# Cosine-similarity causal attention with MLP position bias and quantised gated FFN

A Trainium2 kernel in raw Bass, and a series of changes to it. Each change is traced through the code, then its result is given.

The kernel gives each engine its own instruction stream and orders the streams with counted semaphores. A start-up part loads weights, runs a small MLP that makes the relative-position table, and projects batch 0. `over_batches` then walks 8 batches of 16 heads, with batch 0 straight, a loop of three trips over two batches each, the last batch, and 15 flush steps. In each step a stage handles the head that lies its own lag behind `s.h`, so scores, exponentials, normalisation, transposes, copies to `pT` and value matmuls of different heads overlap, while the next batch is projected into buffers of the other parity. After the loop the vector engine scales and quantises the activations, the gated feed-forward runs, and the sync queue stores `res`.

## The inputs

The reference program's inputs, by name, type and shape:

~~~text
x: float32 [8, 256, 128]
cond_64: float32 [8, 64]
mask_BxS_bf1: bool [8, 256]
L0_cond_g_norm: float32 [128]
L0_cond_Wq: float32 [128, 1024]
L0_cond_Wkv: float32 [128, 128]
L0_cond_q_scale: float32 [64]
L0_cond_k_scale: float32 [64]
L0_cond_null_attn_bias: float32 [16]
L0_cond_w0: float32 [1, 128]
L0_cond_b0: float32 [128]
L0_cond_g0: float32 [128]
L0_cond_w1: float32 [128, 128]
L0_cond_b1: float32 [128]
L0_cond_g1: float32 [128]
L0_cond_w2: float32 [128, 16]
L0_cond_b2: float32 [16]
L0_cond_Wout: float32 [1024, 128]
L0_cond_g_out: float32 [128]
L0_ffn_clip_x: float32 [1]
L0_ffn_clip_down: float32 [1]
L0_ffn_w_gate: float32 [352, 128]
L0_ffn_w_up: float32 [352, 128]
L0_ffn_w_down: float32 [128, 352]
~~~

## The kernel

This version passes the check below. Parts that the changes do not touch are left out, as marked.

~~~python
from contextlib import ExitStack
import concourse.bass as bass
from concourse import mybir
F32 = mybir.dt.float32
F32R = mybir.dt.float32r
BF16 = mybir.dt.bfloat16
I8 = mybir.dt.int8
I32 = mybir.dt.int32
U8 = mybir.dt.uint8
ALU = mybir.AluOpType
ACT = mybir.ActivationFunctionType
AX = mybir.AxisListType
P = 128
B, N, C = 8, 256, 128
H, D = 16, 64
HP = H // 2
I = 352
IT = -(-I // P)
IL = I - (IT - 1) * P
SCALE = 8.0
EPS = 1e-5
QMAX = 127.0
NEG = -1.0e38
KEYS1 = N + 2
KEYS0 = P + 2
KEYS = KEYS1 + KEYS0
BW = N + 1
TABW = N + P - 1
L_EXP, L_RECIP, L_NORM, L_TRANS, L_EVAC, L_VAL, L_OUT = 1, 2, 2, 5, 6, 8, 9
NULLS = [(par, at, w) for par in range(2) for at, w in ((0, 1), (KEYS1 - 1, 2), (KEYS - 1, 1))]
FLUSH = 15
class Step:
    def __init__(self, b, parity, h, kind="loop"):
        self.b, self.parity, self.h, self.kind = b, parity, h, kind
        self.live = kind != "flush"
        self.next = (b + 1, 1 - parity) if kind in ("loop", "first") else None
        self.prev = (b - 1, 1 - parity) if kind != "first" else None
    def head(self, lag):
        h = self.h - lag
        if h >= 0:
            return (self.b * H + h, self.parity, h) if self.live else None
        return ((self.b - 1) * H + h + H, 1 - self.parity, h + H) if self.kind != "first" else None
    def pair(self, lag):
        h = self.h - lag
        return self.b * HP + h // 2 if h >= 0 else (self.b - 1) * HP + (h + H) // 2
def held(eng, sem, value, passed):
    eng.wait_ge(sem, value)
    eng.sem_inc(passed, 1)
def over_batches(eng, step):
    for h in range(H):
        step(Step(0, 0, h, "first"))
    with eng.Fori(0, (B - 2) // 2) as i:
        for h in range(H):
            step(Step(2 * i + 1, 1, h))
        for h in range(H):
            step(Step(2 * i + 2, 0, h))
    for h in range(H):
        step(Step(B - 1, 1, h, "last"))
    for h in range(FLUSH):
        step(Step(B, 0, h, "flush"))
def build(nc, x, cond, mask, g_norm, Wq, Wkv, q_scale, k_scale, null_bias, w0, b0, g0, w1, b1, g1, w2, b2,
          Wout, g_out, clip_x, clip_down, w_gate, w_up, w_down, out):
    table_dram = nc.dram_tensor("relative_table", [H, TABW], F32, kind="Internal")
    with ExitStack() as ctx:
        def sb(name, shape, dt=F32):
            return ctx.enter_context(nc.sbuf_tensor(name, shape, dt))
        def sem(name):
            return ctx.enter_context(nc.semaphore(name))
# ... lines 69 to 71 left out
        X = sb("X", [P, 2 * B, C])
# ... lines 73 to 164 left out
        bank = [ctx.enter_context(nc.psum_tensor(f"bank{i}", [P, 512], F32)) for i in range(8)]
# ... lines 166 to 195 left out
        dve_passed, pool_passed = sem("dve_passed"), sem("pool_passed")
        x8, scaled, v_ready = sem("x8"), sem("scaled"), sem("v_ready")
        x_dram = x.rearrange("b (t p) c -> p (b t) c", p=P)
        out_dram = out.rearrange("b (t p) c -> p (b t) c", p=P)
        def row(v):
            return v.partition_broadcast(P)
        def col(v):
            return v.rearrange("(p a) -> p a", a=1)
        block = ctx.enter_context(nc.Block())
        @block.sync
        def _(sp):
            sp.dma_start(X[:, 0:2, :], x_dram[:, 0:2, :]).then_inc(ld_x0, 16)
            for dst, src in ((nb[:, :], row(null_bias)), (mask_u[:, :], mask.rearrange("(a b) n -> a (b n)", a=1))):
                sp.dma_start(dst, src).then_inc(ld_rows, 16)
            for dst, src in ((w2s[:, :], w2), (b2c[:, :], col(b2)), (b1b[:, :], row(b1)), (g1b[:, :], row(g1))):
                sp.dma_start(dst, src).then_inc(ld_mlp, 16)
            for dst, src in ((gcol[:, :], col(g_norm)), (wkv[:, :], Wkv), (wq[:, :], Wq),
                             (condk[:, :], row(cond[0])), (qs[:, :], row(q_scale)), (ks[:, :], row(k_scale))):
                sp.dma_start(dst, src).then_inc(ld_proj, 16)
            sp.wait_ge(mlp_v, 11)
            sp.wait_ge(consts, 10)
            sp.dma_start(table_dram.ap(), table[:, :]).then_inc(table_out, 16)
            sp.wait_ge(table_out, 16)
            for k in range(4):
                toeplitz = bass.AP(table_dram, 4 * k * TABW, [[1, P], [TABW, 4], [1, N]])
                sp.dma_start(bias[:, 4 * k:4 * k + 4, 1:BW], toeplitz).then_inc(ld_bias[k], 16)
            for dst, src in ((wrow[:, 0, 0:IT - 1, :], w_gate[0:(IT - 1) * P, :].rearrange("(t p) c -> p t c", p=P)),
                             (wrow[:, 1, 0:IT - 1, :], w_up[0:(IT - 1) * P, :].rearrange("(t p) c -> p t c", p=P)),
                             (wrow[0:IL, 0, IT - 1, :], w_gate[(IT - 1) * P:I, :]),
                             (wrow[0:IL, 1, IT - 1, :], w_up[(IT - 1) * P:I, :]),
                             (wrow[:, 2, :, :].rearrange("p t c -> p (t c)")[:, 0:I], w_down),
                             (clips[:, 0:1], row(clip_x)), (clips[:, 1:2], row(clip_down))):
                sp.dma_start(dst, src).then_inc(ld_ffn, 16)
            for dst, src in ((vcol[0:D, :], col(cond[1])), (vcol[D:P, :], col(cond[1])), (gout[:, :], col(g_out))):
                sp.dma_start(dst, src).then_inc(ld_misc, 16)
            for k in range(4):
                sp.wait_ge(res_ready, k + 1)
                sp.dma_start(out_dram[:, 4 * k:4 * k + 4, :], res[:, 4 * k:4 * k + 4, :]).then_inc(stored, 16)
            sp.wait_ge(stored, 16 * 4)
        @block.gpsimd
        def _(pool):
            pool.memset(ident[:, :], 0.0).then_inc(consts, 1)
            pool.memset(neghalf[:, :], -0.5).then_inc(consts, 1)
            pool.iota(pos_i[:, :], pattern=[[P, 2]], base=0, channel_multiplier=1).then_inc(iota_done, 1)
            pool.wait_ge(consts, 2)
            pool.affine_select(out=ident[:, :], in_=ident[:, :], compare_op=ALU.not_equal, fill=1.0, base=0,
                               pattern=[[-1, P]], channel_multiplier=1).then_inc(consts, 1)
            pool.memset(kz[:, :, :], 0.0).then_inc(consts, 1)
            pool.memset(table[:, 0:P - 1], NEG).then_inc(consts, 1)
            pool.memset(mrow[:, :, :], 0.0).then_inc(consts, 1)
            pool.memset(ones_row[:, :], 0.0).then_inc(consts, 1)
            pool.memset(vnull[:, :, :], 0.0).then_inc(consts, 1)
            pool.memset(wrow[:, 0:2, IT - 1, :], 0.0).then_inc(consts, 1)
            pool.memset(wrow[:, 2, IT - 1, IL:P], 0.0).then_inc(consts, 1)
            def power(src, dst, n, width, before, clamped, done, eps):
                before()
                if eps:
                    pool.tensor_scalar(src, src, EPS, 1.0, ALU.add, ALU.mult).then_inc(clamped, 1)
                else:
                    pool.tensor_scalar(src, src, 1e-24, None, ALU.max).then_inc(clamped, 1)
                pool.wait_ge(clamped, n + 1)
                pool.tensor_tensor(dst, src, neghalf[:, 0:width], ALU.pow).then_inc(done, 1)
            def x_power(n):
                power(mv[:, :, 1], rstd[:, :], n, 2, lambda: held(pool, x_aggr, 2 * (n + 1), pool_passed), x_eps, x_rstd, True)
            def k_power(n):
                power(kn2[:, :], rk[:, :], n, 2, lambda: held(pool, k_n2, 2 * (n + 1), pool_passed), k_clamp, k_rk, False)
            def q_power(c, q):
                power(qn2[:, q, :], rq[:, q, :], c, 8, lambda: held(pool, q_n2, c + 1, pool_passed), q_clamp, q_rq, False)
            def y_power(m):
                power(omv[:, :, 1], ors[:, :], m, 2, lambda: held(pool, y_aggr, 2 * (m + 1), pool_passed), y_eps, y_rstd, True)
            def mlp_power(layer):
                pool.wait_ge(mlp_v, 3 + 4 * layer)
                power(mmv[:, :, 1], mrs[:, :], 2 * layer, 2, lambda: None, mlp_p, mlp_p, True)
# ... lines 269 to 275 left out
            k_power(0)
            pool.wait_ge(ld_rows, 16 * 2)
            pool.tensor_copy(bias[:, :, 0:1], nb[:, :].unsqueeze(2)).then_inc(w_p, 1)
            for q in range(4):
                q_power(q, q)
            def step(s):
                if s.next:
# ... lines 283 to 287 left out
                    if s.h in (3, 6, 9, 12):
                        q_power(4 * n + s.h // 3 - 1, s.h // 3 - 1)
                if s.prev and s.h == 11:
                    y_power(s.prev[0])
                if head := s.head(L_NORM):
                    g, par, h = head
                    held(pool, inverted, g + 1, pool_passed)
                    for t, cols in ((1, slice(0, N + 1)), (0, slice(KEYS1, KEYS1 + P + 1))):
                        pool.tensor_scalar(prob[:, par, h, cols], prob[:, par, h, cols], rrow[:, par, h, t:t + 1],
                                           1.0, ALU.mult, ALU.mult).then_inc(normed, 1)
            over_batches(pool, step)
            for k in range(2):
                pool.wait_ge(f_v, 1 + 4 * k)
                pool.partition_all_reduce(gmax[:, k:k + 1], amax[:, k:k + 1], P,
                                          bass.bass_isa.ReduceOp.absmax).then_inc(f_p, 1)
        @block.scalar
        def _(act):
            for dst, src in ((w0b[:, :], row(w0[0])), (b0b[:, :], row(b0)), (g0b[:, :], row(g0)), (w1s[:, :], w1)):
                act.dma_start(dst, src).then_inc(ld_mlp0, 16)
            def xT_evac(n, par):
                act.wait_ge(xT_done, n + 1)
                act.copy(xT[par][:, :], misc[:, 0:N]).then_inc(xT_ready, 1)
                act.copy(xTr[:, :], misc[:, 0:N][:, ::-1]).then_inc(xT_ready, 1)
            def kv_evac(n):
                act.wait_ge(kv_done, n + 1)
                act.copy(kv[:, :, :], misc[:, N:2 * N].rearrange("p (t c) -> p t c", t=2)).then_inc(kv_ready, 1)
            def v_copy(n, par):
                if not isinstance(n, int) or n > 1:
                    act.wait_ge(o_done, HP * (n - 1))
                act.wait_ge(kv_ready, n + 1)
                act.copy(val[par][:, :, :], kv[:, :, D:2 * D]).then_inc(v_ready, 1)
            def kT_evac_hi(n, par):
                act.wait_ge(kT_done, n + 1)
                keysT = misc[:, :].rearrange("p (a k) -> p a k", a=2)
                act.copy(kTh[par][:, :, 1:N + 1], keysT).then_inc(kT_hi, 1)
                act.copy(kTh[par][:, :, KEYS1 + 1:KEYS1 + P + 1], keysT[:, :, P:N]).then_inc(kT_hi, 1)
            def q_square(c, ps):
                act.wait_ge(q_done, c + 1)
                act.wait_ge(q_n2, c) if not isinstance(c, int) or c > 0 else None
                act.activation(sq[:, :, :], ps[:, :].rearrange("p (h d) -> p h d", d=D), ACT.Square).then_inc(q_sq, 1)
            def qT_evac_hi(c, q, par):
                act.wait_ge(qT_done, c + 1)
                act.copy(qTh[par][:, 4 * (q // 2):4 * (q // 2) + 4, P * (q % 2):P * (q % 2) + P],
                         qT_ps[:, :].rearrange("p (k i) -> p k i", k=4)).then_inc(qT_hi, 1)
            def mlp_silu(layer):
                act.wait_ge(mlp_v, 5 + 4 * layer)
                act.activation(hid[:, :, :], hidn[:, :, :], ACT.Silu).then_inc(mlp_a, 1)
                act.wait_ge(mlp_t, 2 * layer + 1)
                act.copy(hidT[:, :], bank[0][:, 0:N]).then_inc(mlp_a, 1)
# ... lines 337 to 352 left out
            def ffn_weights(h):
                if h in (8, 9, 10):
                    k = h - 8
                    act.wait_ge(w_t, k + 1)
                    act.copy(wT[:, k, :, :], misc[:, 0:IT * P].rearrange("p (t c) -> p t c", t=IT)).then_inc(w_a, 1)
                if h == 11:
                    act.wait_ge(w_t, 5)
                    act.copy(sdrow[:, :], misc[:, 0:C]).then_inc(w_a, 1)
                    act.copy(unull[:, :], misc[0:H, C:2 * C]).then_inc(w_a, 1)
                if h == 12:
                    act.activation(sig[:, :], clips[:, :], ACT.Exp, scale=-1.0).then_inc(w_a, 1)
            def step(s):
                if head := s.head(L_EXP):
                    g, par, h = head
                    for t, cols in ((1, slice(0, N + 1)), (0, slice(KEYS1, KEYS1 + P + 1))):
                        act.wait_ge(scored, 2 * g + (1 if t else 2))
                        act.activation(prob[:, par, h, cols], score[:, h % 4, cols], ACT.Exp, scale=-1.0,
                                       bias=negmax[:, par, h, t:t + 1],
                                       accum_out=rowsum[:, par, h, t:t + 1]).then_inc(exped, 1)
                if head := s.head(L_EVAC):
                    g, par, h = head
                    act.wait_ge(pT_done, g + 1)
                    pair = s.pair(L_EVAC)
                    if not isinstance(pair, int) or pair > 1:
                        act.wait_ge(o_done, pair - 1)
                    act.copy(pT[:, h % 4, :], trans_ps[h % 2][:, 0:3 * P]).then_inc(pT_ready, 1)
                if s.next:
                    n, par = s.next
                    if s.h == 2:
                        xT_evac(n, par)
                    if s.h == 3:
                        kv_evac(n)
                    if s.h == 6:
                        kT_evac_hi(n, par)
                    if s.h == 9:
                        v_copy(n, par)
                    if s.h in (2, 5, 8, 11):
                        q_square(4 * n + s.h // 3, q_ps)
                    if s.h in (5, 8, 11, 14):
                        q = (s.h - 5) // 3
                        qT_evac_hi(4 * n + q, q, par)
                if s.kind == "first":
                    if s.h in (1, 4):
                        qT_evac_hi(2 + s.h // 4, 2 + s.h // 4, 0)
                    ffn_weights(s.h)
                if s.prev and s.h == 9:
                    m, _ = s.prev
                    act.wait_ge(n_done, m + 1)
# ... lines 401 to 416 left out
        def _(pe):
            def xT_make(n):
                pe.wait_ge(x_norm, 2 * (n + 1))
                for t in range(2):
                    last = pe.transpose(misc[:, t * P:t * P + P], xn[:, t, :], ident[:, :])
                last.then_inc(xT_done, 1)
            def kv_make(n):
                pe.wait_ge(xT_ready, 2 * (n + 1))
                for t in range(2):
                    last = pe.matmul(misc[:, N + t * P:N + t * P + P], xTr[:, t * P:t * P + P], wkv[:, :],
                                     start=True, stop=True)
                last.then_inc(kv_done, 1)
            def kT_make(n):
                pe.wait_ge(kz_ready, n + 1)
                for a in range(2):
                    for t in range(2):
                        last = pe.transpose(misc[:, a * N + t * P:a * N + t * P + P], kz[:, t, a * P:a * P + P],
                                            ident[:, :])
                last.then_inc(kT_done, 1)
            def q_make(n, q, par, ps):
                c = 4 * n + q
                if not isinstance(c, int) or c >= 4:
                    pe.wait_ge(q_norm, c)
                pe.wait_ge(xT_ready, 2 * n + 1)
                pe.matmul(ps[:, :], xT[par][:, P * (q % 2):P * (q % 2) + P],
                          wq[:, 512 * (q // 2):512 * (q // 2) + 512], start=True, stop=True).then_inc(q_done, 1)
            def qT_make(c):
                pe.wait_ge(q_norm, c + 1)
                if not isinstance(c, int) or c > 0:
                    pe.wait_ge(qT_lo, c)
                for k in range(4):
                    last = pe.transpose(qT_ps[:, k * P:k * P + P], qn[:, 2 * k:2 * k + 2, :].rearrange("p a d -> p (a d)"),
                                        ident[:, :])
                last.then_inc(qT_done, 1)
            def mlp_turn(layer):
                pe.wait_ge(mlp_a, 2 * layer + 1)
                for t in range(2):
                    last = pe.transpose(bank[0][:, t * P:t * P + P], hid[:, t, :], ident[:, :])
                last.then_inc(mlp_t, 1)
                pe.wait_ge(mlp_a, 2 * layer + 2)
            pe.wait_ge(consts, 3)
            pe.wait_ge(ld_mlp0, 16 * 4)
            mlp_turn(0)
            for t in range(2):
                last = pe.matmul(bank[1][:, t * P:t * P + P], hidT[:, t * P:t * P + P], w1s[:, :], start=True, stop=True)
            last.then_inc(mlp_t, 1)
            xT_make(0)
            pe.wait_ge(proj_ready, 1)
            kv_make(0)
            mlp_turn(1)
            pe.wait_ge(ld_mlp, 16 * 4)
            pe.matmul(bank[1][0:H, 0:N], w2s[:, :], hidT[:, :], start=True, stop=True).then_inc(mlp_t, 1)
            pe.wait_ge(proj_ready, 2)
            q_make(0, 0, 0, q_ps0[0])
            q_make(0, 1, 0, q_ps0[1])
            pe.wait_ge(kv_ready, 1)
            pe.wait_ge(null_v, 2)
            for a in range(2):
                last = pe.transpose(misc[:, a * P:a * P + P], kz[:, 0, a * P:a * P + P], ident[:, :])
            last.then_inc(null_t, 1)
            q_make(0, 2, 0, q_ps0[2])
            pe.wait_ge(null_v, 2 + len(NULLS))
            kT_make(0)
            q_make(0, 3, 0, q_ps0[3])
            for q in range(2):
                qT_make(q)
            pe.wait_ge(mask_ready, 3)
            pe.wait_ge(mlp_v, 11)
            def ffn_weights(h):
                if h in (8, 9, 10):
                    k = h - 8
                    pe.wait_ge(w_v, 5 + k)
                    pe.wait_ge(kT_lo, 4)
                    if k:
                        pe.wait_ge(w_a, k)
                    for t in range(IT):
                        last = pe.matmul(misc[:, t * P:t * P + P], wintb[:, k, t, :], identb[:, :],
                                         start=True, stop=True)
                    last.then_inc(w_t, 1)
                if h == 11:
                    pe.wait_ge(w_a, 3)
                    pe.wait_ge(w_v, 10)
                    pe.matmul(misc[:, 0:C], wrow[:, 2, 0, :], ident[:, :], start=True, stop=True).then_inc(w_t, 1)
                    pe.wait_ge(ld_wout, 16)
                    for k in range(HP):
                        last = pe.matmul(misc[0:H, C:2 * C], vnull[:, k, :], wout[:, k, :], start=k == 0,
                                         stop=k == HP - 1)
                    last.then_inc(w_t, 1)
                if h == 15:
                    pe.wait_ge(w_a, 5)
            def step(s):
                if s.live:
                    g = s.b * H + s.h
                    ps = score_ps[s.h % 2]
                    k, a = s.h // 2, s.h % 2
                    if s.h == 0:
                        pe.wait_ge(kT_lo, 2 * (s.b + 1))
                        pe.wait_ge(qT_lo, 2 if s.kind == "first" else 4 * (s.b + 1))
                    if s.h == HP and s.kind == "first":
                        pe.wait_ge(qT_lo, 4)
                    if not isinstance(g, int) or g > 1:
                        pe.wait_ge(scored, 2 * g - 2)
                    pe.matmul(ps[:, 0:KEYS], ones_row[:, :], mrow[:, s.b, :], start=True, stop=True)
                    for t, c0, c1 in ((1, 0, KEYS1), (0, KEYS1, KEYS)):
                        for qq, kk in ((qTh, kTh), (qTh, kTl), (qTl, kTh)):
                            last = pe.matmul(ps[:, c0:c1], qq[s.parity][:, k, t * P:t * P + P],
                                             kk[s.parity][:, a, c0:c1], start=False, stop=qq is qTl,
                                             skip_group_check=True)
                    last.then_inc(s_done, 1)
                if head := s.head(L_TRANS):
                    g, par, h = head
                    pe.wait_ge(normed, 2 * g + 2)
                    if not isinstance(g, int) or g > 1:
                        pe.wait_ge(pT_ready, g - 1)
                    for k, c0 in enumerate((KEYS1 + 1, P + 1, 1)):
                        last = pe.transpose(trans_ps[h % 2][:, k * P:k * P + P], prob[:, par, h, c0:c0 + P], ident[:, :])
                    last.then_inc(pT_done, 1)
                if s.h % 2 and (head := s.head(L_VAL)):
                    g, par, h = head
                    pe.wait_ge(pT_ready, g + 1)
                    if h == 1:
                        pe.wait_ge(v_ready, (s.b if s.h >= L_VAL else s.b - 1) + 1)
                    pair = s.pair(L_VAL)
                    if not isinstance(pair, int) or pair > 0:
                        pe.wait_ge(oT_ready, pair)
                    for blk, c0, c1, i0 in ((1, 0, N, 0), (0, N, N + P, P)):
                        for a in range(2):
                            last = pe.matmul(val_ps[a * D:a * D + D, i0:N], val[par][:, blk, :],
                                             pT[:, (h - 1 + a) % 4, c0:c1], start=blk == 1, stop=blk == 0,
                                             skip_group_check=True)
                    last.then_inc(o_done, 1)
                if s.kind == "first":
                    if s.h in (1, 3):
                        qT_make(2 + s.h // 2)
                    ffn_weights(s.h)
                if s.next:
                    n, par = s.next
                    if s.h == 2:
                        if not isinstance(n, int):
                            pe.wait_ge(yT_ready, n - 1)
                        xT_make(n)
                    if s.h == 3:
                        kv_make(n)
                    if s.h == 6:
                        kT_make(n)
                    if s.h in (2, 5, 8, 11):
                        q_make(n, s.h // 3, par, q_ps)
                    if s.h in (5, 8, 11, 14):
                        qT_make(4 * n + (s.h - 5) // 3)
                if s.prev:
                    m, par = s.prev
                    if s.h == 9:
                        if s.next:
                            pe.wait_ge(kT_lo, 2 * (s.b + 2))
                        else:
                            pe.wait_ge(yT_ready, m + 1)
                        for t, at in ((0, KEYS1), (1, 0)):
                            last = pe.transpose(misc[0:H, N + t * P:N + t * P + P], prob[:, par, :, at], ident[:, :])
                        last.then_inc(n_done, 1)
                    if s.h == 10:
                        pe.wait_ge(n_ready, m + 1)
                        pe.wait_ge(oT_ready, HP * (m + 1))
                        for t in range(2):
                            for k in range(HP):
# ... lines 581 to 611 left out
        def _(dve):
            def x_stats(n):
                for t in range(2):
                    dve.bn_stats(stat[:, t, :], X[:, 2 * n + t, :]).then_inc(x_stat, 1)
                held(dve, x_stat, 2 * (n + 1), dve_passed)
                for t in range(2):
                    dve.bn_aggr(mv[:, t, :], stat[:, t, :]).then_inc(x_aggr, 1)
            def x_normalise(n):
                dve.wait_ge(x_rstd, n + 1)
                dve.wait_ge(x_aggr, 2 * (n + 1))
                for t in range(2):
                    dve.tensor_scalar(xn[:, t, :], X[:, 2 * n + t, :], mv[:, t, 0:1], rstd[:, t:t + 1],
                                      ALU.subtract, ALU.mult).then_inc(x_norm, 1)
            def k_norm2(n):
                dve.wait_ge(kv_ready, n + 1)
                for t in range(2):
                    dve.tensor_tensor_reduce(ksq[:, t, :], kv[:, t, 0:D], kv[:, t, 0:D], 1.0, 0.0,
                                             ALU.mult, ALU.add, kn2[:, t:t + 1]).then_inc(k_n2, 1)
            def k_scale_out(src, t):
                dst = kz[:, t, :].rearrange("p (a r) -> p a r", r=D)[:, 0::3, :]
                return dve.scalar_tensor_tensor(dst, src.unsqueeze(1).broadcast_to([P, 2, D]), rk[:, t:t + 1],
                                                qks[:, :].unsqueeze(1).broadcast_to([P, 2, D]), ALU.mult, ALU.mult)
            def k_normalise(n):
                dve.wait_ge(k_rk, n + 1)
                for t in range(2):
                    last = k_scale_out(kv[:, t, 0:D], t)
                last.then_inc(kz_ready, 1)
            def kT_evac_lo(n, par):
                dve.wait_ge(kT_hi, 2 * (n + 1))
                keysT = misc[:, :].rearrange("p (a k) -> p a k", a=2)
                for c0, k0, w in ((1, 0, N), (KEYS1 + 1, P, P)):
                    dve.tensor_tensor(kTl[par][:, :, c0:c0 + w], keysT[:, :, k0:k0 + w],
                                      kTh[par][:, :, c0:c0 + w].bitcast(F32), ALU.subtract).then_inc(kT_lo, 1)
            def q_norm2(c, q):
                dve.wait_ge(q_sq, c + 1)
                dve.tensor_reduce(qn2[:, q, :], sq[:, :, :], AX.X, ALU.add).then_inc(q_n2, 1)
            def q_normalise(c, q, ps):
                dve.wait_ge(q_rq, c + 1)
                if not isinstance(c, int) or c > 0:
                    dve.wait_ge(qT_done, c)
                dve.tensor_tensor(qn[:, :, :], ps[:, :].rearrange("p (h d) -> p h d", d=D),
                                  rq[:, q, :].unsqueeze(2).broadcast_to([P, 8, D]), ALU.mult).then_inc(q_norm, 1)
            def qT_evac_lo(c, q, par):
                dve.wait_ge(qT_hi, c + 1)
                dst = (slice(None), slice(4 * (q // 2), 4 * (q // 2) + 4), slice(P * (q % 2), P * (q % 2) + P))
                dve.tensor_tensor(qTl[par][dst], qT_ps[:, :].rearrange("p (k i) -> p k i", k=4),
                                  qTh[par][dst].bitcast(F32), ALU.subtract).then_inc(qT_lo, 1)
            def mlp_norm(k, g):
                layer = k // 4
                dve.wait_ge(mlp_v, k)
                for t in range(2):
                    last = dve.bn_stats(mst[:, t, :], hid[:, t, :])
                last.then_inc(w_v, 1)
                dve.wait_ge(w_v, layer + 1)
                for t in range(2):
                    last = dve.bn_aggr(mmv[:, t, :], mst[:, t, :])
                last.then_inc(mlp_v, 1)
                dve.wait_ge(mlp_p, 2 * layer + 2)
                for t in range(2):
                    last = dve.tensor_scalar(hidn[:, t, :], hid[:, t, :], mmv[:, t, 0:1], mrs[:, t:t + 1],
                                             ALU.subtract, ALU.mult)
                last.then_inc(mlp_v, 1)
                dve.wait_ge(mlp_v, k + 2)
                dve.tensor_tensor(hidn[:, :, :], hidn[:, :, :], g[:, :].unsqueeze(1).broadcast_to([P, 2, C]),
                                  ALU.mult).then_inc(mlp_v, 1)
            dve.wait_ge(iota_done, 1)
            dve.tensor_copy(pos[:, :], pos_i[:, :]).then_inc(mlp_v, 1)
            dve.wait_ge(mlp_v, 1)
            dve.wait_ge(ld_mlp0, 16 * 4)
            for t in range(2):
                last = dve.scalar_tensor_tensor(hid[:, t, :], w0b[:, :], pos[:, t:t + 1], b0b[:, :], ALU.mult, ALU.add)
            last.then_inc(mlp_v, 1)
            mlp_norm(2, g0b)
            dve.wait_ge(ld_rows, 16 * 2)
            dve.wait_ge(consts, 10)
            dve.memset(ones_row[0:1, :], 1.0).then_inc(mask_ready, 1)
            mask_v = mask_u[:, :].rearrange("p (b n) -> p b n", b=B)
            dve.tensor_scalar(mrow[0:1, :, 1:N + 1], mask_v[:, :, ::-1], 1.0, -NEG, ALU.subtract,
                              ALU.mult).then_inc(mask_ready, 1)
            dve.tensor_scalar(mrow[0:1, :, KEYS1 + 1:KEYS1 + P + 1], mask_v[:, :, ::-1][:, :, P:N], 1.0, -NEG,
                              ALU.subtract, ALU.mult).then_inc(mask_ready, 1)
            dve.wait_ge(ld_x0, 16)
            x_stats(0)
            dve.wait_ge(ld_proj, 16 * 6)
            dve.tensor_scalar(wkv[:, :], wkv[:, :], gcol[:, 0:1], None, ALU.mult).then_inc(proj_ready, 1)
            dve.tensor_tensor_reduce(ksq[:, 0, :], condk[:, :], condk[:, :], 1.0, 0.0, ALU.mult, ALU.add,
                                     kn2[:, 0:1]).then_inc(null_v, 1)
            x_normalise(0)
            dve.wait_ge(mlp_t, 2)
            dve.wait_ge(ld_mlp, 16 * 4)
            dve.tensor_tensor(hid[:, :, :], bank[1][:, 0:N].rearrange("p (t c) -> p t c", t=2),
                              b1b[:, :].unsqueeze(1).broadcast_to([P, 2, C]), ALU.add).then_inc(mlp_v, 1)
            mlp_norm(6, g1b)
            dve.tensor_scalar(wq[:, :], wq[:, :], gcol[:, 0:1], None, ALU.mult).then_inc(proj_ready, 1)
            dve.scalar_tensor_tensor(qks[:, :], qs[:, :], SCALE, ks[:, :], ALU.mult, ALU.mult).then_inc(proj_ready, 1)
            dve.wait_ge(consts, 10)
            dve.tensor_copy(identb[:, :], ident[:, :]).then_inc(mlp_v, 1)
            dve.wait_ge(proj_ready, 3)
            dve.wait_ge(null_p, 2)
            k_scale_out(condk[:, :], 0).then_inc(null_v, 1)
            k_norm2(0)
            q_norm2(0, 0)
            dve.wait_ge(mlp_t, 4)
            dve.tensor_scalar(table[:, P - 1:TABW], bank[1][0:H, 0:N], b2c[:, 0:1], None, ALU.add).then_inc(mlp_v, 1)
            dve.wait_ge(null_a, len(NULLS))
            for par, at, w in NULLS:
                dve.tensor_tensor(kTl[par][:, :, at:at + w],
                                  misc[:, 0:2 * P].rearrange("p (a k) -> p a k", a=2)[:, :, 0:w],
                                  kTh[par][:, :, at:at + w].bitcast(F32), ALU.subtract).then_inc(null_v, 1)
            k_normalise(0)
            q_norm2(1, 1)
            kT_evac_lo(0, 0)
            dve.sem_inc(yT_ready, 1)
            q_norm2(2, 2)
            q_normalise(0, 0, q_ps0[0])
            q_norm2(3, 3)
            qT_evac_lo(0, 0, 0)
            q_normalise(1, 1, q_ps0[1])
            qT_evac_lo(1, 1, 0)
            def ffn_weights(h):
                if h == 3:
                    dve.wait_ge(ld_ffn, 16 * 7)
                    dve.tensor_reduce(wmax[:, 0:2, :], wrow[:, 0:2, :, :], AX.X, ALU.max,
                                      apply_absolute_value=True).then_inc(w_v, 1)
                if h == 4:
                    dve.tensor_reduce(wmax[:, 2, 0:1], wrow[:, 2, :, :].rearrange("p t c -> p (t c)"), AX.X, ALU.max,
                                      apply_absolute_value=True).then_inc(w_v, 1)
                    dve.wait_ge(w_v, 4)
                    dve.tensor_copy(wmax[:, 2, 1:IT], wmax[:, 2, 0:1].broadcast_to([P, IT - 1])).then_inc(ffn_w, 1)
                    dve.wait_ge(ffn_w, 1)
                    dve.tensor_scalar(wsc[:, :, :], wmax[:, :, :], 1.0 / QMAX, 1e-30, ALU.mult,
                                      ALU.max).then_inc(ffn_w, 1)
                    dve.wait_ge(ffn_w, 2)
                    dve.reciprocal(winv[:, :, :], wsc[:, :, :]).then_inc(ffn_w, 1)
                if h in (5, 6, 7):
                    k = h - 5
                    dve.wait_ge(ffn_w, 3)
                    dve.tensor_tensor(wint[:, k, :, :], wrow[:, k, :, :],
                                      winv[:, k, :].unsqueeze(2).broadcast_to([P, IT, P]), ALU.mult).then_inc(ffn_w, 1)
                    dve.wait_ge(ffn_w, 4 + k)
                    dve.tensor_copy(wintb[:, k, :, :], wint[:, k, :, :]).then_inc(w_v, 1)
                if h == 8:
                    dve.tensor_copy(wrow[:, 2, 0, :], wsc[:, 2, 0:1].broadcast_to([P, P])).then_inc(w_v, 1)
                    dve.wait_ge(ld_misc, 16 * 3)
                    for a in range(2):
                        dst = vnull[a * D:a * D + D, :, :].rearrange("p k h -> p (k h)")[:, a::H + 2]
                        dve.tensor_copy(dst, vcol[a * D:a * D + D, 0:1].broadcast_to([D, HP])).then_inc(w_v, 1)
                if h == 15:
                    dve.wait_ge(w_a, 6)
                    dve.tensor_scalar(sig[:, :], sig[:, :], 1.0, None, ALU.add).then_inc(ffn_w, 1)
                    dve.wait_ge(ffn_w, 7)
                    dve.reciprocal(sig[:, :], sig[:, :]).then_inc(ffn_w, 1)
            dve.wait_ge(w_p, 1)
            def step(s):
# ... lines 766 to 813 left out
                if s.prev:
# ... lines 815 to 822 left out
                    if s.h == 12:
                        dve.wait_ge(y_rstd, m + 1)
                        for t in range(2):
                            dve.tensor_scalar(yn[:, t, :], misc[:, t * P:t * P + P], omv[:, t, 0:1], ors[:, t:t + 1],
                                              ALU.subtract, ALU.mult).then_inc(y_norm, 1)
                    if s.h == 14:
                        dve.wait_ge(yT_done, m + 1)
# ... lines 830 to 835 left out
            def scales(k):
                dve.wait_ge(f_p, k + 1)
                dve.scalar_tensor_tensor(asc[:, k:k + 1], sig[:, k:k + 1], 1.0 / QMAX, gmax[:, k:k + 1], ALU.mult,
                                         ALU.mult).then_inc(f_v, 1)
                dve.wait_ge(f_v, 2 + 4 * k)
                dve.reciprocal(ainv[:, k:k + 1], asc[:, k:k + 1]).then_inc(f_v, 1)
                dve.wait_ge(f_v, 3 + 4 * k)
            def h_absmax(n):
                k, f = n // IT, n % IT
                dve.wait_ge(h_ready, n + 1)
                dve.tensor_reduce(hmax[:, f, k:k + 1], hT[:, f, 512 * k:512 * k + 512], AX.X, ALU.max,
                                  apply_absolute_value=True).then_inc(hmax_ready, 1)
            dve.wait_ge(y_max, B)
            dve.tensor_reduce(amax[:, 0:1], ymax[:, :], AX.X, ALU.max).then_inc(f_v, 1)
            scales(0)
            dve.tensor_scalar(sgu[:, :, :], wsc[:, 0:2, :], asc[:, 0:1], None, ALU.mult).then_inc(f_v, 1)
            for k in range(4):
                cols = slice(512 * k, 512 * k + 512)
                dve.tensor_scalar(xq[:, cols], yT[:, cols], ainv[:, 0:1], None, ALU.mult).then_inc(x8, 1)
            for k in range(4):
                cols = slice(512 * k, 512 * k + 512)
                dve.wait_ge(x8, k + 1)
                dve.tensor_copy(xqb[:, cols], xq[:, cols]).then_inc(xq_ready, 1)
            for k in range(4):
                for f in range(IT):
                    n = k * IT + f
                    dve.wait_ge(gate_ready, n + 1)
                    dve.scalar_tensor_tensor(hT[:, f, 512 * k:512 * k + 512], up_ps[f][:, :], sgu[:, 1, f:f + 1],
                                             gate[:, n % 2, :], ALU.mult, ALU.mult).then_inc(h_ready, 1)
                    if n:
                        h_absmax(n - 1)
# ... lines 867 to 870 left out
            for f in range(IT):
                dve.tensor_scalar(hq[:, f, :], hT[:, f, :], ainv[:, 1:2], None, ALU.mult).then_inc(f_v, 1)
            dve.tensor_scalar(sds[:, :], sdrow[:, :], asc[:, 1:2], None, ALU.mult).then_inc(f_v, 1)
            dve.wait_ge(f_v, 11)
            for k in range(4):
                dve.wait_ge(down_done, k + 1)
                dve.tensor_tensor(res[:, 4 * k:4 * k + 4, :], down_ps[k % 2][:, :].rearrange("p (j c) -> p j c", j=4),
                                  sds[:, :].unsqueeze(1).broadcast_to([P, 4, C]), ALU.mult).then_inc(scaled, 1)
                dve.wait_ge(scaled, k + 1)
                dve.tensor_tensor(res[:, 4 * k:4 * k + 4, :], res[:, 4 * k:4 * k + 4, :], X[:, 4 * k:4 * k + 4, :],
                                  ALU.add).then_inc(res_ready, 1)
_INS = ['x', 'cond_64', 'mask_BxS_bf1', 'L0_cond_g_norm', 'L0_cond_Wq', 'L0_cond_Wkv', 'L0_cond_q_scale',
# ... lines 883 to 885 left out
_OUTS = [((B, N, C), 'float32')]
def kernel(**inputs):
# ... lines 888 to 893 left out
    for name in _INS:
        a = _np.ascontiguousarray(inputs[name])
        arrays[f"in_{name}_dram"] = a
        args.append(nc.dram_tensor(f"in_{name}_dram", a.shape, _mybir.dt.from_np(a.dtype), kind="ExternalInput").ap())
    for i, (shape, dtype) in enumerate(_OUTS):
        dt = _mybir.dt.from_np(_np.dtype(dtype))
        args.append(nc.dram_tensor(f"out_{i}_dram", shape, dt, kind="ExternalOutput").ap())
# ... lines 901 to 905 left out
~~~

## The check

Each version is built for the chip and then run in the instruction-level simulator with its race detector on. The run must end, and the outputs must be finite and agree with the reference within bounds. A version can fail by a data race (a PSUM bank conflict among them), a semaphore race, a deadlock, NaN or inf, wrong values, a read of memory that it has not written, or a refusal by the build. The simulator fills memory that was never written with NaN and refuses most reads of bytes that still belong to an earlier tile.

## Change 1, to the kernel above

~~~diff
--- before.py
+++ after.py
@@ -26,7 +26,7 @@
 KEYS = KEYS1 + KEYS0
 BW = N + 1
 TABW = N + P - 1
-L_EXP, L_RECIP, L_NORM, L_TRANS, L_EVAC, L_VAL, L_OUT = 1, 2, 2, 5, 6, 8, 9
+L_EXP, L_RECIP, L_NORM, L_TRANS, L_EVAC, L_VAL, L_OUT = 1, 2, 2, 4, 5, 6, 7
 NULLS = [(par, at, w) for par in range(2) for at, w in ((0, 1), (KEYS1 - 1, 2), (KEYS - 1, 1))]
 FLUSH = 15
 class Step:
@@ -205,13 +205,11 @@
         @block.sync
         def _(sp):
             sp.dma_start(X[:, 0:2, :], x_dram[:, 0:2, :]).then_inc(ld_x0, 16)
-            for dst, src in ((nb[:, :], row(null_bias)), (mask_u[:, :], mask.rearrange("(a b) n -> a (b n)", a=1))):
-                sp.dma_start(dst, src).then_inc(ld_rows, 16)
-            for dst, src in ((w2s[:, :], w2), (b2c[:, :], col(b2)), (b1b[:, :], row(b1)), (g1b[:, :], row(g1))):
-                sp.dma_start(dst, src).then_inc(ld_mlp, 16)
             for dst, src in ((gcol[:, :], col(g_norm)), (wkv[:, :], Wkv), (wq[:, :], Wq),
                              (condk[:, :], row(cond[0])), (qs[:, :], row(q_scale)), (ks[:, :], row(k_scale))):
                 sp.dma_start(dst, src).then_inc(ld_proj, 16)
+            for dst, src in ((nb[:, :], row(null_bias)), (mask_u[:, :], mask.rearrange("(a b) n -> a (b n)", a=1))):
+                sp.dma_start(dst, src).then_inc(ld_rows, 16)
             sp.wait_ge(mlp_v, 11)
             sp.wait_ge(consts, 10)
             sp.dma_start(table_dram.ap(), table[:, :]).then_inc(table_out, 16)
@@ -302,8 +300,11 @@
                                           bass.bass_isa.ReduceOp.absmax).then_inc(f_p, 1)
         @block.scalar
         def _(act):
-            for dst, src in ((w0b[:, :], row(w0[0])), (b0b[:, :], row(b0)), (g0b[:, :], row(g0)), (w1s[:, :], w1)):
+            for dst, src in ((w0b[:, :], row(w0[0])), (b0b[:, :], row(b0))):
                 act.dma_start(dst, src).then_inc(ld_mlp0, 16)
+            for dst, src in ((g0b[:, :], row(g0)), (w1s[:, :], w1), (b1b[:, :], row(b1)),
+                             (g1b[:, :], row(g1)), (w2s[:, :], w2), (b2c[:, :], col(b2))):
+                act.dma_start(dst, src).then_inc(ld_mlp, 16)
             def xT_evac(n, par):
                 act.wait_ge(xT_done, n + 1)
                 act.copy(xT[par][:, :], misc[:, 0:N]).then_inc(xT_ready, 1)
@@ -384,7 +385,7 @@
                         kv_evac(n)
                     if s.h == 6:
                         kT_evac_hi(n, par)
-                    if s.h == 9:
+                    if s.h == 7:
                         v_copy(n, par)
                     if s.h in (2, 5, 8, 11):
                         q_square(4 * n + s.h // 3, q_ps)
@@ -455,7 +456,7 @@
                 last.then_inc(mlp_t, 1)
                 pe.wait_ge(mlp_a, 2 * layer + 2)
             pe.wait_ge(consts, 3)
-            pe.wait_ge(ld_mlp0, 16 * 4)
+            pe.wait_ge(ld_mlp, 16 * 6)
             mlp_turn(0)
             for t in range(2):
                 last = pe.matmul(bank[1][:, t * P:t * P + P], hidT[:, t * P:t * P + P], w1s[:, :], start=True, stop=True)
@@ -681,15 +682,8 @@
             for t in range(2):
                 last = dve.scalar_tensor_tensor(hid[:, t, :], w0b[:, :], pos[:, t:t + 1], b0b[:, :], ALU.mult, ALU.add)
             last.then_inc(mlp_v, 1)
+            dve.wait_ge(ld_mlp, 16 * 6)
             mlp_norm(2, g0b)
-            dve.wait_ge(ld_rows, 16 * 2)
-            dve.wait_ge(consts, 10)
-            dve.memset(ones_row[0:1, :], 1.0).then_inc(mask_ready, 1)
-            mask_v = mask_u[:, :].rearrange("p (b n) -> p b n", b=B)
-            dve.tensor_scalar(mrow[0:1, :, 1:N + 1], mask_v[:, :, ::-1], 1.0, -NEG, ALU.subtract,
-                              ALU.mult).then_inc(mask_ready, 1)
-            dve.tensor_scalar(mrow[0:1, :, KEYS1 + 1:KEYS1 + P + 1], mask_v[:, :, ::-1][:, :, P:N], 1.0, -NEG,
-                              ALU.subtract, ALU.mult).then_inc(mask_ready, 1)
             dve.wait_ge(ld_x0, 16)
             x_stats(0)
             dve.wait_ge(ld_proj, 16 * 6)
@@ -697,12 +691,11 @@
             dve.tensor_tensor_reduce(ksq[:, 0, :], condk[:, :], condk[:, :], 1.0, 0.0, ALU.mult, ALU.add,
                                      kn2[:, 0:1]).then_inc(null_v, 1)
             x_normalise(0)
+            dve.tensor_scalar(wq[:, :], wq[:, :], gcol[:, 0:1], None, ALU.mult).then_inc(proj_ready, 1)
             dve.wait_ge(mlp_t, 2)
-            dve.wait_ge(ld_mlp, 16 * 4)
             dve.tensor_tensor(hid[:, :, :], bank[1][:, 0:N].rearrange("p (t c) -> p t c", t=2),
                               b1b[:, :].unsqueeze(1).broadcast_to([P, 2, C]), ALU.add).then_inc(mlp_v, 1)
             mlp_norm(6, g1b)
-            dve.tensor_scalar(wq[:, :], wq[:, :], gcol[:, 0:1], None, ALU.mult).then_inc(proj_ready, 1)
             dve.scalar_tensor_tensor(qks[:, :], qs[:, :], SCALE, ks[:, :], ALU.mult, ALU.mult).then_inc(proj_ready, 1)
             dve.wait_ge(consts, 10)
             dve.tensor_copy(identb[:, :], ident[:, :]).then_inc(mlp_v, 1)
@@ -721,6 +714,13 @@
             k_normalise(0)
             q_norm2(1, 1)
             kT_evac_lo(0, 0)
+            dve.wait_ge(ld_rows, 16 * 2)
+            dve.memset(ones_row[0:1, :], 1.0).then_inc(mask_ready, 1)
+            mask_v = mask_u[:, :].rearrange("p (b n) -> p b n", b=B)
+            dve.tensor_scalar(mrow[0:1, :, 1:N + 1], mask_v[:, :, ::-1], 1.0, -NEG, ALU.subtract,
+                              ALU.mult).then_inc(mask_ready, 1)
+            dve.tensor_scalar(mrow[0:1, :, KEYS1 + 1:KEYS1 + P + 1], mask_v[:, :, ::-1][:, :, P:N], 1.0, -NEG,
+                              ALU.subtract, ALU.mult).then_inc(mask_ready, 1)
             dve.sem_inc(yT_ready, 1)
             q_norm2(2, 2)
             q_normalise(0, 0, q_ps0[0])
~~~

The change shortens the lags from `L_TRANS` to `L_OUT`, moves `v_copy` to step 7, reorders the start-up loads between `ld_mlp0`, `ld_mlp` and `ld_rows`, and reorders the vector prologue. Two things are to be checked: whether the loads that increment `ld_mlp0` reach every count waited for on it, and whether `o_done` orders the last read of `val[par]` before `v_copy` overwrites it.

The scalar queue's group on `ld_mlp0` shrinks from four loads to two, `w0b` and `b0b`. Each adds 16, so its total falls from 64 to 32. `g0b` and `w1s` now count on `ld_mlp`, where six loads give the 96 that `pe.wait_ge(ld_mlp, 16 * 6)` asks for. The vector engine still executes `dve.wait_ge(ld_mlp0, 16 * 4)`, which needs 64.

The vector engine has raised `mlp_v` once, for `pos`, and its write of `hid` stands behind that wait, so `mlp_v` stays at 1. `mlp_power(0)` needs `mlp_v` at 3, `mlp_silu(0)` needs 5, and the sync queue needs 11. `mlp_turn(0)` needs `mlp_a` at 1, which `mlp_silu(0)` would bring. Every engine waits on the vector engine, and the vector engine waits for 32 counts that no remaining load carries.

For `val[par]`, the previous user is batch n-2, and `HP * (n - 1)` counts eight groups for each of batches 0 to n-2. That place holds, but the tensor engine never leaves its prologue. The kernel deadlocks.

Verdict: it deadlocks.

Result: the version deadlocked.

~~~text
DeadlockException: Deadlock detected!
simulate(): machine quiescent with 37 timeline(s) still parked — deadlock:
  core 0 I-105: parked on SemWait { wait: SyncWait { sync_type: semaphore, id: 119, ant_name: Some("mlp_v"), wait_mode: sem_ge_imm, wait_value: Some(3), wait_reg: None }, receive_overhead_ns: 35 }
  core 0 I-107: parked on DeviceAcquire { device: Engine { engine: Pool, component: WAIT_STAGE }, role: OTHER, parts: DeviceParts { mask: 65535, mode: 0 } }
  core 0 I-109: parked on DeviceAcquire { device: Engine { engine: Pool, component: WAIT_STAGE }, role: OTHER, parts: DeviceParts { mask: 65535, mode: 0 } }
  core 0 I-1630: parked on DeviceAcquire { device: Engine { engine: PE, component: WAIT_STAGE }, role: OTHER, parts: DeviceParts { mask: 65535, mode: 0 } }
[cut]
~~~

## Change 2, to the kernel above

~~~diff
--- before.py
+++ after.py
@@ -212,6 +212,8 @@
             for dst, src in ((gcol[:, :], col(g_norm)), (wkv[:, :], Wkv), (wq[:, :], Wq),
                              (condk[:, :], row(cond[0])), (qs[:, :], row(q_scale)), (ks[:, :], row(k_scale))):
                 sp.dma_start(dst, src).then_inc(ld_proj, 16)
+            for dst, src in ((nb[:, :], row(null_bias)), (mask_u[:, :], mask.rearrange("(a b) n -> a (b n)", a=1))):
+                sp.dma_start(dst, src).then_inc(ld_rows, 16)
             sp.wait_ge(mlp_v, 11)
             sp.wait_ge(consts, 10)
             sp.dma_start(table_dram.ap(), table[:, :]).then_inc(table_out, 16)
@@ -302,8 +304,11 @@
                                           bass.bass_isa.ReduceOp.absmax).then_inc(f_p, 1)
         @block.scalar
         def _(act):
-            for dst, src in ((w0b[:, :], row(w0[0])), (b0b[:, :], row(b0)), (g0b[:, :], row(g0)), (w1s[:, :], w1)):
+            for dst, src in ((w0b[:, :], row(w0[0])), (b0b[:, :], row(b0))):
                 act.dma_start(dst, src).then_inc(ld_mlp0, 16)
+            for dst, src in ((g0b[:, :], row(g0)), (w1s[:, :], w1), (b1b[:, :], row(b1)),
+                             (g1b[:, :], row(g1)), (w2s[:, :], w2), (b2c[:, :], col(b2))):
+                act.dma_start(dst, src).then_inc(ld_mlp, 16)
             def xT_evac(n, par):
                 act.wait_ge(xT_done, n + 1)
                 act.copy(xT[par][:, :], misc[:, 0:N]).then_inc(xT_ready, 1)
~~~

The change adds a second issue of the `ld_rows` loads and moves the scalar queue's `g0b` and `w1s` into a six-load group on `ld_mlp`, leaving the sync queue's loads in place. Two things are to be checked: whether `ld_mlp0` can reach the `16 * 4` its waits require, and whether each of `b1b`, `g1b`, `w2s`, `b2c`, `nb` and `mask_u` is fully written before its readers pass their waits.

Two loads, `w0b` and `b0b`, remain on `ld_mlp0`, which makes 32. Both `pe.wait_ge(ld_mlp0, 16 * 4)` and the vector engine's equal wait need 64, so both engines would stay parked. That is a deadlock, but it shows only once everything else has stopped.

`b1b` is loaded by the sync queue as its sixth transfer and now also by the scalar queue as its fifth. No wait stands before either one. The Trainium skill, page "DMA: Bandwidth & Descriptors", says that the queues interleave on the same engines and that only a waited completion semaphore orders two transfers. The two writes of `b1b` are therefore unordered, a data race at start-up, before the machine can fall quiet. `w2s`, `b2c` and `g1b` are doubled too, but their later copies stand seventh or eighth. `nb` and `mask_u` repeat further down the sync queue.

Equal bytes written twice would leave a chip's `b1b` intact. The counts are harmed, however: `ld_mlp` now collects 160, and a wait for 64 no longer proves that `w2s` has landed.

Verdict: it fails with a data race.

Result: the version failed with a data race.

~~~text
RaceCondition: Single-core race (core 0)
WRITE(b1b) without proper synchronization with prior op WRITE(b1b) that updates ld_mlp to 80, but this WRITE only waited on ld_mlp >= 0. Both are SDMA packets (numbered per (queue, engine) ring, over the whole run, in the order their producers registered them): prior is packets on HWDGE queue of Activation (qActDynamicHW) engines 0,1,2,3,4,5,6,7,8,9,10,11,12,13,14,15 (#4 on engine 0); current is packets on HWDGE queue of SP (qSPDynamicHW) engines 0,1,2,3,4,5,6,7,8,9,10,11,12,13,14,15 (#5 on engine 0): different DMA queues, and nothing but a waited semaphore orders packets across queues. Remedy [cut]
[cut]
~~~

## Change 3, to the kernel above

~~~diff
--- before.py
+++ after.py
@@ -26,7 +26,7 @@
 KEYS = KEYS1 + KEYS0
 BW = N + 1
 TABW = N + P - 1
-L_EXP, L_RECIP, L_NORM, L_TRANS, L_EVAC, L_VAL, L_OUT = 1, 2, 2, 5, 6, 8, 9
+L_EXP, L_RECIP, L_NORM, L_TRANS, L_EVAC, L_VAL, L_OUT = 1, 2, 2, 4, 5, 6, 7
 NULLS = [(par, at, w) for par in range(2) for at, w in ((0, 1), (KEYS1 - 1, 2), (KEYS - 1, 1))]
 FLUSH = 15
 class Step:
~~~

The change shortens `L_TRANS`, `L_EVAC`, `L_VAL` and `L_OUT` from 5, 6, 8, 9 to 4, 5, 6, 7 and alters nothing else. Two things are to be checked: whether the `o_done` wait at `L_EVAC` still protects each `pT` slot from overwriting before its pair is read, and whether the `s.h % 2` test at `L_VAL` still selects the second head of each pair.

The scalar engine writes `pT[:, h % 4, :]` in step h+5. That slot last held head h-4, of pair p-2. `act.wait_ge(o_done, pair - 1)` asks for p-1 increments, one per pair from 0 to p-2, and each sits on the last matmul of its group. The Trainium skill, page "TensorE: Matmul & The Clock Gate", has matmuls complete in program order, so the slot's readers are finished. The count names pairs, and `s.pair(L_EVAC)` shifts with the head. It is also reachable: the odd head of pair p-2 is h-3 or h-4, and its group is issued in step h+3 or h+2. Pairs 0 and 1 fill fresh slots and skip the wait.

At `L_VAL` the head is `s.h - 6`, plus 16 when negative. Both numbers are even, so an odd `s.h` gives an odd h, and `(h - 1 + a) % 4` names both heads of the pair. `pT_ready` at g+1 counts the copies up to head h's, made in step h+5, one step before. The `oT_ready` wait concerns pair p-1, whose odd head falls under `L_OUT` in step h+5. Head 1 falls on step 7, where `s.h >= L_VAL` selects `s.b + 1`. Both places hold.

Verdict: it passes the check.

Result: the version passed the check.

## Change 4, to the kernel above

~~~diff
--- before.py
+++ after.py
@@ -384,7 +384,7 @@
                         kv_evac(n)
                     if s.h == 6:
                         kT_evac_hi(n, par)
-                    if s.h == 9:
+                    if s.h == 7:
                         v_copy(n, par)
                     if s.h in (2, 5, 8, 11):
                         q_square(4 * n + s.h // 3, q_ps)
~~~

The change moves the scalar engine's `v_copy` for the next batch from step 9 to step 7, with every lag unchanged. Two things are to be checked: whether `o_done` can reach `HP * (n - 1)` without scalar-engine work queued behind `v_copy`, and whether that count covers the last matmul reading the `val[par]` that `v_copy` overwrites.

`v_copy(n, par)` runs in batch n-1 and waits for `o_done` at 8(n-1). The last group counted, heads 14 and 15 of batch n-2, is issued in step 15+8-16 = 7. It needs head 15's copy to `pT`, made in scalar step 5, and `oT_ready` for heads 12 and 13, which fall under `L_OUT` in step 6. Ahead of it in tensor step 7, the score of head 7 needs `scored` through head 5, and head 2's transposes need its exponential from scalar step 3 and head 0's copy from step 6. All this scalar work precedes `v_copy`. In step 8 the copy of head 2 already waits for `pair - 1`, the same 8(n-1), so only head 7's exponential newly falls behind that wait, and none of these instructions uses it.

`val` alternates by parity, so the overwritten half belongs to batch n-2. Eight groups per batch make 8(n-1) cover batches 0 to n-2. Each increment is on a group's last matmul, and the Trainium skill, page "TensorE: Matmul & The Clock Gate", has matmuls complete in program order. For n = 1 the half is unread and the wait is skipped. `kv_ready` at n+1 comes from `kv_evac(n)` in step 3. Both places hold.

Verdict: it passes the check.

Result: the version passed the check.
